# Splitting the ScalarE copies of the transposed K and Q out of PSUM into two scheduled halves

A Trainium2 kernel in raw Bass, reviewed for correctness before it was run.

## The reference

~~~python
import numpy as np
import jax
import jax.numpy as jnp
def _softmax(x, axis=-1):
    return jax.nn.softmax(x, axis=axis)
def _gelu(x):
    return jax.nn.gelu(x, approximate=True)
def _silu(x):
    return jax.nn.silu(x)
def _sigmoid(x):
    return jax.nn.sigmoid(x)
def _layernorm(x, axis=-1, eps=1e-05):
    m = jnp.mean(x, axis=axis, keepdims=True)
    v = jnp.var(x, axis=axis, keepdims=True)
    return (x - m) / jnp.sqrt(v + eps)
def _scatter_add(tgt, idx, src, axis=0):
    return tgt.at[idx].add(src)
def _segment_sum(src, seg, n):
    return jax.ops.segment_sum(src, seg, n)
kernel_name = 'mk_seq_postln_d1_jaxref_r8_65ff3b'
def setup_inputs(seed: int=0):
    np.random.seed(seed)
    _w = jnp.asarray
    def _L0_attn_setup():
        import jax, jax.numpy as jnp
        import numpy as np
        B, S, H, HS, BLK = (4, 512, 16, 128, 64)
        D = HS // H
        key = jax.random.key(seed)
        ks = jax.random.split(key, 7)
        s = np.float32(1.0 / np.sqrt(HS))
        return {'hidden_states': jax.random.normal(ks[0], (B, S, HS), jnp.float32), 'Wq': jax.random.normal(ks[1], (HS, HS), jnp.float32) * s, 'bq': jax.random.normal(ks[2], (HS,), jnp.float32) * s, 'Wk': jax.random.normal(ks[3], (HS, HS), jnp.float32) * s, 'bk': jax.random.normal(ks[4], (HS,), jnp.float32) * s, 'Wv': jax.random.normal(ks[5], (HS, HS), jnp.float32) * s, 'bv': jax.random.normal(ks[6], (HS,), jnp.float32) * s}
    _L0_attn_in = _L0_attn_setup()
    def _L0_ffn_setup():
        import jax, jax.numpy as jnp
        import numpy as np
        B, S, H, NH, E, F = (4, 128, 128, 16, 8, 512)
        D = H // NH
        EPS = 1e-05
        def _layernorm(x, g, b):
            mu = jnp.mean(x, axis=-1, keepdims=True)
            var = jnp.var(x, axis=-1, keepdims=True)
            return (x - mu) * jax.lax.rsqrt(var + EPS) * g + b
        key = jax.random.key(seed)
        ks = jax.random.split(key, 16)
        s = 0.02
        return {'x': jax.random.normal(ks[0], (B, S, H), jnp.float32), 'ln1_g': jnp.ones((H,), jnp.float32), 'ln1_b': jnp.zeros((H,), jnp.float32), 'ln2_g': jnp.ones((H,), jnp.float32), 'ln2_b': jnp.zeros((H,), jnp.float32), 'wq': jax.random.normal(ks[1], (H, H), jnp.float32) * s, 'bq': jnp.zeros((H,), jnp.float32), 'wk': jax.random.normal(ks[2], (H, H), jnp.float32) * s, 'bk': jnp.zeros((H,), jnp.float32), 'wv': jax.random.normal(ks[3], (H, H), jnp.float32) * s, 'bv': jnp.zeros((H,), jnp.float32), 'wo': jax.random.normal(ks[4], (H, H), jnp.float32) * s, 'bo': jnp.zeros((H,), jnp.float32), 'gate_w': jax.random.normal(ks[5], (H, E), jnp.float32) * s, 'gate_b': jnp.zeros((E,), jnp.float32), 'w1': jax.random.normal(ks[6], (E, H, F), jnp.float32) * s, 'b1': jnp.zeros((E, F), jnp.float32), 'w2': jax.random.normal(ks[7], (E, F, H), jnp.float32) * s, 'b2': jnp.zeros((E, H), jnp.float32)}
    _L0_ffn_in = _L0_ffn_setup()
    _d = {'L0_attn_hidden_states': _L0_attn_in['hidden_states'], 'L0_attn_Wq': _L0_attn_in['Wq'], 'L0_attn_bq': _L0_attn_in['bq'], 'L0_attn_Wk': _L0_attn_in['Wk'], 'L0_attn_bk': _L0_attn_in['bk'], 'L0_attn_Wv': _L0_attn_in['Wv'], 'L0_attn_bv': _L0_attn_in['bv'], 'L0_ffn_ln1_g': _L0_ffn_in['ln1_g'], 'L0_ffn_ln1_b': _L0_ffn_in['ln1_b'], 'L0_ffn_ln2_g': _L0_ffn_in['ln2_g'], 'L0_ffn_ln2_b': _L0_ffn_in['ln2_b'], 'L0_ffn_wq': _L0_ffn_in['wq'], 'L0_ffn_bq': _L0_ffn_in['bq'], 'L0_ffn_wk': _L0_ffn_in['wk'], 'L0_ffn_bk': _L0_ffn_in['bk'], 'L0_ffn_wv': _L0_ffn_in['wv'], 'L0_ffn_bv': _L0_ffn_in['bv'], 'L0_ffn_wo': _L0_ffn_in['wo'], 'L0_ffn_bo': _L0_ffn_in['bo'], 'L0_ffn_gate_w': _L0_ffn_in['gate_w'], 'L0_ffn_gate_b': _L0_ffn_in['gate_b'], 'L0_ffn_w1': _L0_ffn_in['w1'], 'L0_ffn_b1': _L0_ffn_in['b1'], 'L0_ffn_w2': _L0_ffn_in['w2'], 'L0_ffn_b2': _L0_ffn_in['b2']}
    _x0 = _d['L0_attn_hidden_states']
    _d['L0_attn_hidden_states'] = jax.random.normal(jax.random.fold_in(jax.random.key(seed), 1), (2, 1024, 128), dtype=_x0.dtype)
    del _x0
    return _d
def reference(L0_attn_hidden_states, L0_attn_Wq, L0_attn_bq, L0_attn_Wk, L0_attn_bk, L0_attn_Wv, L0_attn_bv, L0_ffn_ln1_g, L0_ffn_ln1_b, L0_ffn_ln2_g, L0_ffn_ln2_b, L0_ffn_wq, L0_ffn_bq, L0_ffn_wk, L0_ffn_bk, L0_ffn_wv, L0_ffn_bv, L0_ffn_wo, L0_ffn_bo, L0_ffn_gate_w, L0_ffn_gate_b, L0_ffn_w1, L0_ffn_b1, L0_ffn_w2, L0_ffn_b2):
    def _L0_attn_ref(hidden_states, Wq, bq, Wk, bk, Wv, bv):
        import jax, jax.numpy as jnp
        import numpy as np
        B, S, H, HS, BLK = (4, 512, 16, 128, 64)
        D = HS // H
        b, m, _ = hidden_states.shape
        h, d, wm = (H, D, BLK)
        wn = wm
        nb = m // wm
        scale = np.float32(1.0 / np.sqrt(d))
        def heads(x):
            return x.reshape(b, m, h, d).transpose(0, 2, 1, 3)
        q = heads(hidden_states @ Wq.T + bq)
        k = heads(hidden_states @ Wk.T + bk)
        v = heads(hidden_states @ Wv.T + bv)
        qb = q.reshape(b, h, nb, wm, d)
        kb = k.reshape(b, h, nb, wn, d)
        vb = v.reshape(b, h, nb, wn, d)
        def attend(qx, kx, vx):
            scores = jnp.einsum('bhqd,bhkd->bhqk', qx, kx) * scale
            return jnp.einsum('bhqk,bhkd->bhqd', jax.nn.softmax(scores, axis=-1), vx)
        first_ctx = attend(qb[:, :, 0], k, v)[:, :, None]
        k2 = jnp.concatenate([kb[:, :, 0], kb[:, :, 1], kb[:, :, 2], kb[:, :, -1]], axis=2)
        v2 = jnp.concatenate([vb[:, :, 0], vb[:, :, 1], vb[:, :, 2], vb[:, :, -1]], axis=2)
        second_ctx = attend(qb[:, :, 1], k2, v2)[:, :, None]
        exp_k = jnp.concatenate([kb[:, :, 1:-3], kb[:, :, 2:-2], kb[:, :, 3:-1]], axis=3)
        exp_v = jnp.concatenate([vb[:, :, 1:-3], vb[:, :, 2:-2], vb[:, :, 3:-1]], axis=3)
        mq = qb[:, :, 2:-2]
        inner = jnp.einsum('bhlqd,bhlkd->bhlqk', mq, exp_k) * scale
        first_band = jnp.einsum('bhlqd,bhkd->bhlqk', mq, kb[:, :, 0]) * scale
        last_band = jnp.einsum('bhlqd,bhkd->bhlqk', mq, kb[:, :, -1]) * scale
        band = jnp.concatenate([first_band, inner, last_band], axis=-1)
        aw = jax.nn.softmax(band, axis=-1)
        mid_ctx = jnp.einsum('bhlqk,bhlkd->bhlqd', aw[..., wn:4 * wn], exp_v)
        mid_ctx = mid_ctx + jnp.einsum('bhlqk,bhkd->bhlqd', aw[..., :wn], vb[:, :, 0])
        mid_ctx = mid_ctx + jnp.einsum('bhlqk,bhkd->bhlqd', aw[..., -wn:], vb[:, :, -1])
        k3 = jnp.concatenate([kb[:, :, 0], kb[:, :, -3], kb[:, :, -2], kb[:, :, -1]], axis=2)
        v3 = jnp.concatenate([vb[:, :, 0], vb[:, :, -3], vb[:, :, -2], vb[:, :, -1]], axis=2)
        second_last_ctx = attend(qb[:, :, -2], k3, v3)[:, :, None]
        last_ctx = attend(qb[:, :, -1], k, v)[:, :, None]
        ctx = jnp.concatenate([first_ctx, second_ctx, mid_ctx, second_last_ctx, last_ctx], axis=2)
        return ctx.reshape(b, h, m, d).transpose(0, 2, 1, 3).reshape(b, m, h * d)
    def _L0_ffn_ref(x, ln1_g, ln1_b, ln2_g, ln2_b, wq, bq, wk, bk, wv, bv, wo, bo, gate_w, gate_b, w1, b1, w2, b2):
        import jax, jax.numpy as jnp
        import numpy as np
        B, S, H, NH, E, F = (4, 128, 128, 16, 8, 512)
        D = H // NH
        EPS = 1e-05
        def _layernorm(x, g, b):
            mu = jnp.mean(x, axis=-1, keepdims=True)
            var = jnp.var(x, axis=-1, keepdims=True)
            return (x - mu) * jax.lax.rsqrt(var + EPS) * g + b
        b, s, h = x.shape
        hn = _layernorm(x, ln1_g, ln1_b)
        q = (hn @ wq + bq).reshape(b, s, NH, D).transpose(0, 2, 1, 3)
        k = (hn @ wk + bk).reshape(b, s, NH, D).transpose(0, 2, 1, 3)
        v = (hn @ wv + bv).reshape(b, s, NH, D).transpose(0, 2, 1, 3)
        scores = jnp.einsum('bhqd,bhkd->bhqk', q, k) / jnp.sqrt(jnp.float32(D))
        attn = jax.nn.softmax(scores, axis=-1)
        o = jnp.einsum('bhqk,bhkd->bhqd', attn, v)
        o = o.transpose(0, 2, 1, 3).reshape(b, s, h)
        x = x + (o @ wo + bo)
        hn2 = _layernorm(x, ln2_g, ln2_b).reshape(-1, h)
        logits = hn2 @ gate_w + gate_b
        idx = jnp.argmax(logits, axis=-1)
        mid = jax.nn.relu(jnp.einsum('th,ehf->etf', hn2, w1) + b1[:, None, :])
        y = jnp.einsum('etf,efh->eth', mid, w2) + b2[:, None, :]
        moe = y[idx, jnp.arange(hn2.shape[0])]
        return x + moe.reshape(b, s, h)
    x = L0_attn_hidden_states
    x = _layernorm(x + _L0_attn_ref(x, L0_attn_Wq, L0_attn_bq, L0_attn_Wk, L0_attn_bk, L0_attn_Wv, L0_attn_bv), axis=-1)
    x = _layernorm(x + _L0_ffn_ref(x, L0_ffn_ln1_g, L0_ffn_ln1_b, L0_ffn_ln2_g, L0_ffn_ln2_b, L0_ffn_wq, L0_ffn_bq, L0_ffn_wk, L0_ffn_bk, L0_ffn_wv, L0_ffn_bv, L0_ffn_wo, L0_ffn_bo, L0_ffn_gate_w, L0_ffn_gate_b, L0_ffn_w1, L0_ffn_b1, L0_ffn_w2, L0_ffn_b2), axis=-1)
    return x
_drawn_inputs = setup_inputs
def setup_inputs(seed=0):
    import zlib
    import numpy as np
    out = dict(_drawn_inputs(seed))
    spreads = {'L0_ffn_ln1_g': (1.0, 0.6),
     'L0_ffn_ln1_b': (0.0, 0.8),
     'L0_ffn_ln2_g': (1.0, 0.2),
     'L0_ffn_ln2_b': (0.0, 0.429),
     'L0_ffn_bq': (0.0, 0.8),
     'L0_ffn_bk': (0.0, 0.8),
     'L0_ffn_bv': (0.0, 0.514),
     'L0_ffn_bo': (0.0, 0.1),
     'L0_ffn_gate_b': (0.0, 0.1),
     'L0_ffn_b1': (0.0, 0.532),
     'L0_ffn_b2': (0.0, 0.1)}
    factors = {'L0_attn_bq': 4.509,
     'L0_attn_bk': 8.0,
     'L0_ffn_wq': 8.0,
     'L0_ffn_wk': 8.0,
     'L0_ffn_wv': 7.449,
     'L0_ffn_wo': 3.544}
    for name, (base, spread) in spreads.items():
        noise = np.random.default_rng([zlib.crc32(name.encode()), seed]).standard_normal(out[name].shape)
        drawn = base * np.exp(spread * noise) if base else spread * noise
        out[name] = jnp.asarray(drawn.astype(out[name].dtype))
    for name, factor in factors.items():
        out[name] = (out[name] * factor).astype(out[name].dtype)
    return out
~~~

## The kernel before

This version passed the check below.

Parts that the change does not touch are left out, as marked.

~~~python
from contextlib import ExitStack
import numpy as np
import concourse.bass as bass
from concourse import mybir
ALU = mybir.AluOpType
ACT = mybir.ActivationFunctionType
AX_X = mybir.AxisListType.X
F32 = mybir.dt.float32
I32 = mybir.dt.int32
BF16 = mybir.dt.bfloat16
P = 128
B, SEQ, HS = 2, 1024, 128
H, D = 16, 8
BLK = 64
TT = SEQ // P
G = B * TT
E, F = 8, 512
FC = F // P
PAIRS = H // 2
UNITS = B * PAIRS
SLOTS = G + E
UB = 4
ROW = HS + 1
ROUND = 4
MOE_ORDER = [("w1", 0), ("w1", 1), ("w1", 2), ("w2", 0), ("w1", 3), ("w2", 1), ("w2", 2), ("w2", 3)]
W2_AT, B2_AT, B1_AT = F, F + FC * HS, F + FC * HS + HS
WEXP = B1_AT + FC
SLOT = 64
MROW = 6 * D
SCALE = float(np.float32(1.0 / np.sqrt(D)))
EPS = 1e-5
ROOT_STEPS = 3
HI, MID, LO = (0, 0), (3, 1), (5, 2)
AGAIN = ((0, 1, 0), (0, 2, 0), (0, 4, 3), (1, 3, 0), (1, 5, 0), (1, 4, 1))
def block_col(i):
    return BLK * {0: 0, SEQ // BLK - 1: 1, 1: SEQ // BLK - 1}.get(i, i)
def mm(bank, rows, col, left, right):
    return dict(bank=bank, rows=rows, col=col, left=left, right=right)
ALL, LOW, UPP = (0, P), (0, BLK), (BLK, P)
class Layer:
    pass
def full_layer():
    L = Layer()
# ... lines 44 to 59 left out
    L.kinds = ["full"]
    L.at = dict(MT=2, OT=9, K=14, Q=7, V=16)
    L.lead, L.cut, L.late = 12, 142, dict(K=7, V=5)
    return L
def block_layer():
    L = Layer()
# ... lines 66 to 105 left out
                v = [(h, 0, e, (i * P, P), "full", t, 0) for i, t in enumerate(ts)]
                n = 512
            elif kind == 2:
                mms = [mm(0, ALL, 0, (0, P), (P, 512))]
                v = [(h, 0, e, (0, 384), "full", 0, P), (h, 1, e, (384, P), "full", 0, 0)]
                n = 512
            elif kind == 3:
                mms = [mm(0, ALL, 0, (0, P), (640, 384)),
                       mm(0, LOW, 384, (block_col(14), BLK), (t7, BLK)),
                       mm(0, UPP, 384, (block_col(13), BLK), (t7, BLK)),
                       mm(0, LOW, 448, (block_col(2), BLK), (t7 + BLK, BLK)),
                       mm(0, UPP, 448, (block_col(1), BLK), (t7 + BLK, BLK))]
                v = [(h, 1, e, (0, 384), "full", 0, P),
                     (h, 1, e, (384, BLK), "low", TT - 1, 384), (h, 1, e, (384, BLK), "upp", t6, 384),
                     (h, 1, e, (448, BLK), "low", t1, 448), (h, 1, e, (448, BLK), "upp", TT - 1, 448)]
                n = 512
            elif kind == 4:
                mms = [mm(0, ALL, (j - 1) * P, (j * P, P), (j * P, P)) for j in range(1, 5)]
                v = [(h, j // 4, e, ((j - 1) * P, P), "full", j, j % 4 * P) for j in range(1, 5)]
                n = 512
            else:
                mms = [mm(0, ALL, (j - 5) * P, (j * P, P), (j * P, P)) for j in (5, 6)]
                v = [(h, 1, e, ((j - 5) * P, P), "full", j, j % 4 * P) for j in (5, 6)]
                for j in range(1, 5):
                    mms += single(j, 256 + (j - 1) * BLK)
                    v += single_v(h, e, j, 256 + (j - 1) * BLK)
                n = 512
            tiles.append(dict(n=n, mms=[(h, m) for m in mms]))
            per_head.append(v)
        for a, b in zip(*per_head):
            group["mms"] += [a, b]
        groups.append(group)
    mms, per_head = [], []
    for h in range(2):
        v = []
        for j in (5, 6):
            col = h * P + (j - 5) * BLK
            mms += [(h, m) for m in single(j, col)]
            v += single_v(h, 12, j, col)
        per_head.append(v)
    tiles.append(dict(n=2 * P, mms=mms))
    groups.append(dict(last=12, mms=[x for pair in zip(*per_head) for x in pair]))
    L.exp_tiles, L.av_groups = tiles, groups
    L.ring = len(tiles)
    L.av_slot = [2 * g + 3 for g in range(6)] + [14]
    L.kinds = ["full", "low", "upp"]
    L.at = dict(MT=3, OT=5, K=7, Q=4, V=8)
    L.lead, L.cut, L.late = 10, 20, dict(K=4, V=2)
    return L
def mark_ends(L):
    flat = [(g, i, m[:2]) for g, gr in enumerate(L.av_groups) for i, m in enumerate(gr["mms"])]
    first, last = {}, {}
    for g, i, key in flat:
        first.setdefault(key, (g, i))
        last[key] = (g, i)
    for g, gr in enumerate(L.av_groups):
        gr["mms"] = [m + (first[m[:2]] == (g, i), last[m[:2]] == (g, i)) for i, m in enumerate(gr["mms"])]
    return L
def unit_acts(L, li):
    S, acts = L.slots, []
    for u in range(UNITS):
        acts += [(u * S + e, 0, "EXP", u, e) for e in range(len(L.exp_tiles))]
        t0 = (u - 1) * S - L.lead
        acts += [(t0 + s, 1, "MAX", u, m) for m, s in enumerate(L.max_slot)]
        acts += [(u * S + s, 2, "AV", u, g) for g, s in enumerate(L.av_slot)]
        acts += [(u * S + L.av_slot[-1], 3, "OE", u, 0)]
        acts += [(t0 + S + L.at["MT"], 4, "MT", u, 0), ((u + 1) * S + L.at["OT"], 5, "OT", u, 0)]
        acts += [((u - 1) * S + L.at["V"], 8, "V", u, 0)]
        acts += [(t0 - L.at["K"], 6, "K", u, 0), (t0 - L.at["Q"], 7, "Q", u, 0)]
    return [(t, p, kind, li, u, k) for t, p, kind, u, k in acts]
QKV_STEPS = [("XT", 0, 0), ("XT", 1, 2)] + [("PJ", t, 3 + t) for t in range(TT)] + \
    [("PART", (0, 0), 8), ("PART", (0, 1), 9), ("PART", (1, 0), 11), ("PART", (0, 2), 12), ("LO", (0, 0), 14),
     ("LO", (0, 1), 15), ("PART", (1, 1), 13), ("PART", (1, 2), 16), ("LO", (1, 0), 18), ("LO", (1, 1), 19)]
NORM_STEPS = [("RES", 0, 0)] + [("SUM", (0, i), 2 + i) for i in range(TT // 2)] + [("ROOT", 0, 5)] + \
    [("SCALE", (0, i), 8 + i) for i in range(TT // 2)] + [("SUM", (1, i), 10 + i) for i in range(TT // 2)] + \
    [("ROOT", 1, 14)] + [("SCALE", (1, i), 16 + i) for i in range(TT // 2)] + [("AFFINE", 0, 18), ("AFFINE", 1, 19)]
POST_STEPS = [("CT", 0, 0), ("CT", 1, 2), ("WO", 0, 4), ("WO", 1, 6)] + \
    [("SUM", (0, i), 8 + i) for i in range(TT // 2)] + [("ROOT", 0, 12)] + \
    [("SCALE", (0, i), 14 + i) for i in range(TT // 2)] + [("AFFINE", 0, 16), ("AFFINE", 1, 18), ("NT", 0, 20),
                                                           ("NT", 1, 22), ("GATE", 0, 24)]
def between(steps, li, b, t0, pace):
    return [(t0 + pace * t, 9, kind, li, b, k) for kind, k, t in steps]
def plan(layers):
    A, F = layers
    RA, RF = 4, 3
    t_f = UNITS * A.slots * RA + 40
    acts = [(RA * a[0],) + a[1:] for a in unit_acts(A, 0)]
    acts += [(t_f + RF * a[0],) + a[1:] for a in unit_acts(F, 1)]
    acts += between(QKV_STEPS, 0, 1, -12 * RA, 6)
    half = PAIRS * A.slots * RA
    acts += between(NORM_STEPS, 1, 0, half + 20 * RA, 4)
    acts += between(QKV_STEPS, 1, 0, half + 40 * RA, 5)
    acts += between(NORM_STEPS, 1, 1, t_f + 12 * RF, 10)
    acts += between(QKV_STEPS, 1, 1, t_f + 80 * RF, 9)
    acts += between(POST_STEPS, 2, 0, t_f + (UNITS - 1) * F.slots * RF - 16 * RF, 5)
    acts += between(POST_STEPS, 2, 1, t_f + (UNITS + 2) * F.slots * RF, 1)
    acts.sort()
    for kind in ("K", "Q", "MAX", "MT", "EXP", "AV", "OE", "OT", "V"):
        mine = [a[3:] for a in acts if a[2] == kind]
        assert mine == sorted(mine)
    shared, before = {}, None
    for _, _, kind, li, u, k in acts:
        if kind in ("K", "Q", "MT", "OT", "XT", "PJ", "CT", "WO", "NT", "GATE"):
            shared[kind, li, u, k] = before
            before = (kind, li, u, k)
    parts, start, rounds = [], -10 ** 9, 2
    for L, r, t0 in ((A, RA, 0), (F, RF, t_f)):
        lo, span = t0 + r * L.cut, r * UB * L.slots
        parts.append((start, lo, 0))
        body = [a for a in acts if lo <= a[0] < lo + span]
        for i in range(1, rounds):
            again = [(t + i * span, p, kind, li, u + i * UB, x) for t, p, kind, li, u, x in body]
            assert again == [a for a in acts if lo + i * span <= a[0] < lo + (i + 1) * span]
            first = [a[2:] for a in body if a[2:] in shared][0]
            assert shared[first][0] == shared[again[[a[2:] for a in body].index(first)][2:]][0]
        parts.append((lo, lo + span, rounds))
        start = lo + rounds * span
    parts.append((start, 10 ** 9, 0))
    return [([a[2:] for a in acts if lo <= a[0] < hi], rounds) for lo, hi, rounds in parts], shared
def build(nc, x, Wq, bq, Wk, bk, Wv, bv, ln1_g, ln1_b, ln2_g, ln2_b, fwq, fbq, fwk, fbk, fwv, fbv, fwo, fbo,
          gate_w, gate_b, w1, b1, w2, b2, out):
    LAYERS = [mark_ends(block_layer()), mark_ends(full_layer())]
    PARTS, SHARED = plan(LAYERS)
    with ExitStack() as ctx:
        def sb(name, shape, dt=F32):
            return ctx.enter_context(nc.sbuf_tensor(name, shape, dt))
        def pb(name, shape, dt=F32):
            return ctx.enter_context(nc.psum_tensor(name, shape, dt))
        def sem(name):
            return ctx.enter_context(nc.semaphore(name))
        X = sb("X", [P, G, HS])
        X1 = sb("X1", [P, G, HS])
        CTX = sb("CTX", [P, TT, B, H * D])
        XT = sb("XT", [P, G * P])
        QKV = sb("QKV", [P, G, 2 * HS])
        VST = sb("VST", [P, TT, B, H * D])
        QK = sb("QK", [P, 2, TT, B, H, SLOT], BF16)
        WQKV = sb("WQKV", [P, 3 * HS])
        WF = sb("WF", [P, 3 * HS])
        BIAS = sb("BIAS", [P, 2, 3 * HS])
        WO = sb("WO", [P, HS])
        GW = sb("GW", [P, E])
        ROWS = sb("ROWS", [P, 5, HS])
        GB = sb("GB", [P, E])
        B1R = sb("B1R", [E * FC, P])
        IDF = sb("IDF", [P, P])
        IDB = sb("IDB", [P, P], BF16)
        QT = [sb(f"QT{i}", [P, SEQ], BF16) for i in range(UB)]
        KT = [sb(f"KT{i}", [P, 2, SEQ], BF16) for i in range(UB)]
        VB = [sb(f"VB{i}", [P, 3, TT, 2, 32]) for i in range(2)]
        PR = sb("PR", [P, 13, 512])
        NM = [sb(f"NM{i}", [P, 2 * TT]) for i in range(2)]
        NR = [sb(f"NR{i}", [P, 2 * TT]) for i in range(2)]
        MS = [sb(f"MS{i}", [P, 2, 3, TT], BF16) for i in range(2)]
        MT = [sb(f"MT{i}", [6 * TT, P], BF16) for i in range(2)]
        OS = sb("OS", [P, 512])
        WRAW = OS[:, 0:3 * HS].rearrange("p (i c) -> p i c", i=3)
        RS = sb("RS", [P, 2 * TT])
        ST = sb("ST", [P, G, 6])
        MV = sb("MV", [P, G, 2])
        VE = sb("VE", [P, G])
        SD = sb("SD", [P, G])
        RD = sb("RD", [P, G])
        NR2 = sb("NR2", [P, G])
        LG = sb("LG", [P, G, E])
        LE = sb("LE", [P, G, E])
        LM = sb("LM", [P, G])
        OH = sb("OH", [P, G, E])
        RANK = sb("RANK", [P, E])
        PREF = sb("PREF", [P, G, E])
        CUM = [sb(f"CUM{i}", [P, G, E]) for i in range(2)]
        TOT = sb("TOT", [P, G, E])
        TL = sb("TL", [P, E])
        EN = [sb(f"EN{i}", [P, E]) for i in range(2)]
        S128 = sb("S128", [P, E])
        POSF = sb("POSF", [P, G])
        POS = sb("POS", [P, G], mybir.dt.uint32)
        EJF = sb("EJF", [P, SLOTS])
        EJ = sb("EJ", [P, SLOTS], mybir.dt.int32)
        CMP = sb("CMP", [P, SLOTS, E])
        JC = sb("JC", [P, SLOTS])
        KC = sb("KC", [P, G])
        TRI = sb("TRI", [P, P])
        ONES = sb("ONES", [P, P])
        free = QK[:].rearrange("p w t b h s -> p (w t b h s)").bitcast(F32)
        WA = free[:, 0:E * WEXP].rearrange("p (e w) -> p e w", e=E)
        o = E * WEXP
        XSB = free[:, o:o + SLOTS * ROW].rearrange("p (s n) -> p s n", n=ROW)
        o += SLOTS * ROW
        WC = [free[:, o + i * WEXP:o + (i + 1) * WEXP] for i in range(3)] + \
            [PR[:, 0:3, :].rearrange("p a b -> p (a b)")[:, 0:WEXP]]
        o += 3 * WEXP
        YT = [free[:, o + i * HS:o + (i + 1) * HS] for i in range(ROUND)]
        HT = [PR[:, i, :] for i in (3, 4, 5, 12)]
        XST = PR[:, 6:6 + SLOTS // 4, :].rearrange("p a b -> p (a b)")
        IDS = sb("IDS", [P, SLOTS], mybir.dt.uint32)
        SPARE = sb("SPARE", [P, ROUND])
        ID1 = [sb(f"ID1{i}", [P, 1], mybir.dt.uint32) for i in range(ROUND)]
        MOE = CTX[:].rearrange("p t b c -> p (t b) c")
        ZERO = PR[:].rearrange("p a b -> p (a b)")[:, 0:8 * ROW]
        XS = nc.dram_tensor("sorted_rows", (SLOTS * P, ROW), F32).ap()
        YS = nc.dram_tensor("results", (ROUND * P + G * P, HS), F32).ap()
        HN2 = QKV[:].rearrange("p g c -> p (g c)")[:, 0:G * ROW].rearrange("p (g c) -> p g c", g=G)
        PM = [pb(f"PM{i}", [P, 1024]) for i in range(2)]
        PE = [pb(f"PE{i}", [P, 512]) for i in range(2)]
        PO = pb("PO", [P, 512])
        PX = pb("PX", [P, 512])
        PXB = PX[:].bitcast(BF16)
        YB = [PE[0][:, 0:HS], PE[1][:, 0:HS], PM[0][:, 0:HS], PM[0][:, 512:512 + HS]]
        TB = [PX, PO, PM[1][:, 512:1024], PM[1][:, 0:512]]
        PMR = [PM[i // 2][:, 512 * (i % 2):512 * (i % 2) + 512] for i in range(4)]
        s_x = [sem(f"s_x{b}") for b in range(B)]; s_w = sem("s_w"); s_b = sem("s_b"); s_ktz = sem("s_ktz"); s_small = sem("s_small"); s_out = sem("s_out")
        s_ident = sem("s_ident"); s_init = sem("s_init"); s_const = sem("s_const"); s_rank = sem("s_rank")
        s_wt = sem("s_wt"); s_wready = sem("s_wready"); s_bscaled = sem("s_bscaled")
        s_src = sem("s_src")
        s_xt = sem("s_xt"); s_xte = sem("s_xte")
        s_proj = sem("s_proj"); s_proje = sem("s_proje")
        s_part = sem("s_part"); s_rem = [sem(f"s_rem{b}") for b in range(B)]
        s_parts = [sem(f"s_parts{b}") for b in range(B)]
        s_trans = sem("s_trans"); s_qk = sem("s_qk"); s_k1 = sem("s_k1")
        s_maxmm = sem("s_maxmm"); s_max = sem("s_max"); s_split = sem("s_split")
        s_mt = sem("s_mt"); s_mte = sem("s_mte"); s_mrow = sem("s_mrow")
        s_sc = sem("s_sc"); s_exp = sem("s_exp"); s_v = sem("s_v")
        s_av = sem("s_av"); s_oe = sem("s_oe"); s_ot = sem("s_ot"); s_rs = sem("s_rs"); s_ctx = sem("s_ctx")
        s_dve = sem("s_dve")
        s_var = sem("s_var"); s_std = sem("s_std"); s_stat = sem("s_stat"); s_norm = sem("s_norm")
        s_res = sem("s_res"); s_newton = sem("s_newton"); s_ln = sem("s_ln"); s_aff = sem("s_aff")
        s_wo = sem("s_wo"); s_woe = sem("s_woe"); s_lg = sem("s_lg"); s_gate = sem("s_gate"); s_oh = sem("s_oh")
        s_count = sem("s_count"); s_pos = sem("s_pos"); s_zero = sem("s_zero"); s_zeroed = sem("s_zeroed")
        s_tri = sem("s_tri"); s_jc = sem("s_jc"); s_we = sem("s_we"); s_scat = sem("s_scat"); s_xs = [sem(f"s_xs{i}") for i in range(SLOTS // 8)]
        s_wc = sem("s_wc"); s_h = sem("s_h"); s_hte = sem("s_hte"); s_ids = sem("s_ids")
        s_y = sem("s_y"); s_ye = sem("s_ye"); s_id = sem("s_id")
        s_back = [sem(f"s_back{i}") for i in range(ROUND)]; s_moe = [sem(f"s_moe{b}") for b in range(B)]
        s_fin = sem("s_fin")
        NCONST = 3 * TT + E
        NX = [len(L.exp_tiles) for L in LAYERS]
        NMX = [len(L.max_steps) for L in LAYERS]
        NAV = [len(L.av_groups) for L in LAYERS]
        BX = [0, UNITS * NX[0]]
        BM = [0, UNITS * NMX[0]]
        BA = [0, UNITS * NAV[0]]
        BU = [0, UNITS]
        def wait(eng, s, value):
            if not (isinstance(value, int) and value <= 0):
                eng.wait_ge(s, value)
        def run(eng, do):
            for acts, rounds in PARTS:
                if not rounds:
                    for kind, li, u, k in acts:
                        do(kind, li, u, u, k)
                else:
                    with eng.Fori(0, rounds) as r:
                        for kind, li, u, k in acts:
                            do(kind, li, u, r * UB + u, k)
        def part(w, t0, b, place):
            return QK[:, w, t0:t0 + 4, b, :, place * D:(place + 1) * D]
        def rest(q, w):
            return QKV[:, 4 * q:4 * q + 4, w * HS:(w + 1) * HS].rearrange("p t (h d) -> p t h d", d=D)
        PART_ORDER = {0: [(0, 0), (1, 0), (0, 2), (1, 2)]}
        for b_ in (1, 2, 3):
            PART_ORDER[b_] = [k for kind, k, _ in QKV_STEPS if kind == "PART" and k[1] in (0, 2)]
        def part_count(li, b, k):
            return 2 * (4 * (2 * li + b) + PART_ORDER[2 * li + b].index(k) + 1)
        def root_steps(eng, ops, s, before, v, y, t):
            for i in range(ROOT_STEPS):
                for j, ins in enumerate((lambda: ops.tensor_tensor(t, y, y, ALU.mult),
                                         lambda: ops.tensor_tensor(t, t, v, ALU.mult),
                                         lambda: ops.tensor_scalar(t, t, -0.5, 1.5, ALU.mult, ALU.add),
                                         lambda: ops.tensor_tensor(y, y, t, ALU.mult))):
                    ins().then_inc(s, 1)
                    eng.wait_ge(s, before + 4 * i + j + 1)
        def exp_bank(li, u0, u, k):
            if li == 1 and isinstance(u, int) and u == UNITS - 1:
                return ([PE[0][:], PE[1][:]] + PMR)[k % 6]
            return PE[(u0 * NX[li] + k) % 2][:]
        def post_count(kind, u, k):
            return 8 + 4 * u + (2 if kind == "NT" else 0) + k + 1
        def kt_free(eng, li, u):
            if isinstance(u, int) and u < UB:
                wait(eng, s_sc, BX[li] + (u - UB + 1) * NX[0])
            else:
                eng.wait_ge(s_sc, BX[li] + (u - UB + 1) * NX[li])
        block = ctx.enter_context(nc.Block())
        @block.sync
        def _(sp):
            for i, w in enumerate((Wq, Wk, Wv)):
                sp.dma_start(WRAW[:, i, :], w[:, :]).then_inc(s_w, 16)
            def load_x(b):
# ... lines 394 to 415 left out
            def do(kind, li, u0, u, k):
                if kind == "MT":
                    sp.wait_ge(s_mte, BU[li] + u + 1)
                    for h in range(2):
                        row = h * SLOT + MROW
                        sp.dma_start(QT[u0 % UB][row:row + 3, :].rearrange("s (t q) -> s t q", t=TT),
                                     MT[u0 % 2][h * 3 * TT:(h + 1) * 3 * TT, :]).then_inc(s_mrow, 16)
            run(sp, do)
            sp.wait_ge(s_trans, 4 * UNITS)
            sp.dma_start(WA[:, :, 0:F], w1.rearrange("e h f -> h e f")).then_inc(s_we, 16)
            for c in range(FC):
# ... lines 427 to 436 left out
            for b in range(B):
                sp.dma_start(MOE[:, b * TT:(b + 1) * TT, :],
                             YS[ROUND * P + b * SEQ:ROUND * P + (b + 1) * SEQ, :].rearrange("(t p) n -> p t n", p=P)).then_inc(s_moe[b], 16)
            for b in range(B):
                g = b * TT
# ... lines 442 to 449 left out
        def _(pool):
# ... lines 451 to 453 left out
            for t in (IDF, IDB):
                nc.gpsimd.affine_select(out=t[:], in_=t[:], compare_op=ALU.not_equal, fill=1.0, base=0,
                                        pattern=[[-1, P]], channel_multiplier=1).then_inc(s_ident, 1)
            for i in range(UB):
                nc.gpsimd.memset(KT[i][:], 0.0).then_inc(s_ktz, 1)
            nc.gpsimd.memset(ONES[:], 1.0).then_inc(s_tri, 1)
            nc.gpsimd.memset(TRI[:], 1.0).then_inc(s_tri, 1)
# ... lines 461 to 477 left out
            def do(kind, li, u0, u, k):
                L = LAYERS[li] if li < 2 else None
# ... lines 480 to 527 left out
                    pool.wait_ge(s_split, c + 1)
                    nc.gpsimd.tensor_tensor(r3, a3, m[:, :, 0, :], ALU.subtract).then_inc(s_split, 1)
                    pool.wait_ge(s_split, c + 2)
                    pool.nop(nofuse=True)
                    nc.gpsimd.tensor_copy(m[:, :, 1, :], r3).then_inc(s_split, 1)
                    pool.wait_ge(s_split, c + 3)
                    nc.gpsimd.tensor_tensor(m[:, :, 2, :], r3, m[:, :, 1, :], ALU.subtract).then_inc(s_split, 1)
            run(pool, do)
            pool.wait_ge(s_pos, 2)
            pool.wait_ge(s_zeroed, 16 * (SLOTS // 8))
            for g in range(G):
                pool.indirect_dma_start(out=XS, out_offset=bass.IndirectOffsetOnAxis(ap=POS[:, g:g + 1], axis=0),
                                        in_=HN2[:, g, :], in_offset=None).then_inc(s_scat, 16)
            for i in range(ROUND):
                nc.gpsimd.tensor_copy(ID1[i][:], SPARE[:, i:i + 1]).then_inc(s_id, 1)
            pool.wait_ge(s_id, ROUND)
            for i in range(ROUND):
                pool.indirect_dma_start(out=YS, out_offset=bass.IndirectOffsetOnAxis(ap=ID1[i][:], axis=0),
                                        in_=TRI[:], in_offset=None).then_inc(s_back[i], 16)
            pool.wait_ge(s_ids, 1)
            with pool.Fori(0, SLOTS // ROUND) as r:
                for i in range(ROUND):
                    n = r * ROUND + i
                    pool.wait_ge(s_back[i], r * 16 + 16)
                    pool.nop(nofuse=True)
                    nc.gpsimd.tensor_copy(ID1[i][:], IDS[:, bass.ds(n, 1)]).then_inc(s_id, 1)
                    pool.wait_ge(s_id, n + ROUND + 1)
                    pool.wait_ge(s_ye, n + ROUND + 1)
                    pool.nop(nofuse=True)
                    pool.indirect_dma_start(out=YS, out_offset=bass.IndirectOffsetOnAxis(ap=ID1[i][:], axis=0),
                                            in_=YT[i], in_offset=None).then_inc(s_back[i], 16)
        @block.scalar
        def _(act):
            act.wait_ge(s_wt, 3)
            nc.scalar.mul(WQKV[:, 0:HS], PX[:, 0:HS], SCALE).then_inc(s_wready, 1)
            nc.scalar.copy(WQKV[:, HS:3 * HS], PX[:, HS:3 * HS]).then_inc(s_wready, 1)
            act.wait_ge(s_b, 16 * 6)
            for i in range(2):
                nc.scalar.mul(BIAS[:, i, 0:HS], BIAS[:, i, 0:HS], SCALE).then_inc(s_bscaled, 1)
            def parts(li, b, half, k):
                q, t0 = 2 * b + half, 4 * half
                if k == 0:
                    act.wait_ge(s_proje, 2 * (G * li + 4 * q + 4))
                else:
                    act.wait_ge(s_rem[b], 4 * li + 2 * half + 2)
                for w in range(2):
                    nc.scalar.copy(part(w, t0, b, (HI, MID)[k // 2][w]), rest(q, w)).then_inc(s_part, 1)
            def transposed(n, q):
                act.wait_ge(s_xt, n + 1)
                nc.scalar.copy(XT[:, q * 512:(q + 1) * 512], (PE[n] if n < 2 else PX)[:]).then_inc(s_xte, 1)
            for q in range(2):
                transposed(q, q)
            for k in (0, 2):
                for q in range(2):
                    parts(0, 0, q, k)
            act.wait_ge(s_small, 16 * 12)
            nc.scalar.mul(WF[:, 0:HS], WF[:, 0:HS], SCALE).then_inc(s_wready, 1)
            def do(kind, li, u0, u, k):
                L = LAYERS[li] if li < 2 else None
                if kind == "XT":
                    transposed(4 * li + 2 * u + k, 2 * u + k)
                if kind in ("CT", "NT"):
                    transposed(post_count(kind, u, k) - 1, 2 * u + k)
                if kind == "K":
                    if li == 0 and isinstance(u, int) and u == 0:
                        act.wait_ge(s_ktz, UB)
                    kt_free(act, li, u)
                    act.wait_ge(s_trans, 2 * BU[li] + 2 * u + 1)
                    nc.scalar.copy(KT[u0 % UB][0:SLOT, 0, :], PXB[0:SLOT, :]).then_inc(s_qk, 1)
                if kind == "PART" and k[1] in (0, 2):
                    parts(li, u, *k)
                if kind == "Q":
                    act.wait_ge(s_trans, 2 * BU[li] + 2 * u + 2)
                    nc.scalar.copy(QT[u0 % UB][:], PXB).then_inc(s_qk, 1)
                if kind == "EXP":
                    n = L.exp_tiles[k]["n"]
                    count = BX[li] + u * NX[li] + k
                    act.wait_ge(s_sc, count + 1)
                    e = k - L.ring
                    du = 0
                    while e < 0:
                        e += NX[li]
                        du -= 1
                    g = [i for i, gr in enumerate(L.av_groups) if gr["last"] >= e][0]
                    if li == 1 and isinstance(u, int) and u + du < 0:
                        act.wait_ge(s_av, BA[1] - NAV[0] + [i for i, gr in enumerate(LAYERS[0].av_groups)
                                                            if gr["last"] >= k][0] + 1)
                    elif not isinstance(u, int) or u + du >= 0:
                        act.wait_ge(s_av, BA[li] + (u + du) * NAV[li] + g + 1)
                    nc.scalar.activation(PR[:, k % L.ring, 0:n], exp_bank(li, u0, u, k)[:, 0:n],
                                         ACT.Exp).then_inc(s_exp, 1)
            act.wait_ge(s_zeroed, 16 * (SLOTS // 8))
            run(act, do)
            act.wait_ge(s_wt, 4)
            nc.scalar.copy(WA[:, :, B1_AT:WEXP], PM[0][:, 0:E * FC].rearrange("p (e c) -> p e c", e=E)).then_inc(s_wready, 1)
            for q in range(SLOTS // 4):
                act.wait_ge(s_xt, 16 + q + 1)
                nc.scalar.copy(XST[:, q * 512:(q + 1) * 512], PE[q % 2][:]).then_inc(s_xte, 1)
            act.wait_ge(s_pos, 3)
            act.wait_ge(s_wready, 4)
            act.wait_ge(s_we, 16 * (2 + FC))
            with act.Fori(0, SLOTS // ROUND) as r:
                for i in range(ROUND):
                    n = r * ROUND + i
                    e = act.value_load(EJ[0:1, bass.ds(n, 1)], min_val=0, max_val=E - 1)
                    act.wait_ge(s_ye, n + 1)
                    act.nop(nofuse=True)
                    nc.scalar.copy(WC[i].unsqueeze(1), WA[:, bass.ds(e, 1), :]).then_inc(s_wc, 1)
        @block.vector
        def _(dve):
            chain = [0]
            def link(ins):
                chain[0] += 1
                ins.then_inc(s_dve, 1)
                dve.wait_ge(s_dve, chain[0])
            def step(ins):
                chain[0] += 1
                ins.then_inc(s_dve, 1)
            nc.vector.memset(ZERO, 0.0).then_inc(s_zero, 1)
            for w in range(2):
                for t in range(TT):
                    nc.vector.memset(QK[:, w, t, :, :, MROW:SLOT], 0.0).then_inc(s_const, 1)
            dve.wait_ge(s_const, 2 * TT)
            for t in range(TT):
                nc.vector.memset(QK[:, 1, t, :, :, MROW:MROW + 3], 1.0).then_inc(s_const, 1)
            for e in range(E):
                nc.vector.memset(RANK[:, e:e + 1], float(E - e)).then_inc(s_const, 1)
            dve.wait_ge(s_const, NCONST)
            def projected(li, g, ps):
                bias = BIAS[:, li, :]
                b, t = divmod(g, TT)
                dve.wait_ge(s_proj, G * li + g + 1)
                if g % TT == 0 and li == 1:
                    dve.wait_ge(s_v, 3 * PAIRS * (b + 1))
                nc.vector.tensor_tensor(QKV[:, g, :], ps[:, 0:2 * HS], bias[:, 0:2 * HS], ALU.add).then_inc(s_proje, 1)
                nc.vector.tensor_tensor(VST[:, t, b, :], ps[:, 2 * HS:3 * HS], bias[:, 2 * HS:3 * HS],
                                        ALU.add).then_inc(s_proje, 1)
            def last_parts(li, b, half, w):
                q, t0 = 2 * b + half, 4 * half
                dve.wait_ge(s_rem[b], 4 * li + 2 * half + 2)
                dve.wait_ge(s_part, part_count(li, b, (half, 2)))
                nc.vector.tensor_tensor(part(w, t0, b, LO[w]), rest(q, w), part(w, t0, b, MID[w]),
                                        ALU.subtract).then_inc(s_parts[b], 1)
                for to, of in [a[1:] for a in AGAIN if a[0] == w]:
                    nc.vector.tensor_copy(part(w, t0, b, to), part(w, t0, b, of)).then_inc(s_parts[b], 1)
            def root_guess(v, y, t):
                link(nc.vector.tensor_scalar(t.bitcast(I32), v.bitcast(I32), 1, None, ALU.logical_shift_right))
# ... lines 675 to 707 left out
            def do(kind, li, u0, u, k):
                L = LAYERS[li] if li < 2 else None
# ... lines 710 to 763 left out
                if kind == "K":
                    if li == 0 and isinstance(u, int) and u == 0:
                        dve.wait_ge(s_ktz, UB)
                    kt_free(dve, li, u)
                    dve.wait_ge(s_trans, 2 * BU[li] + 2 * u + 1)
                    nc.vector.tensor_copy(KT[u0 % UB][SLOT:P, 1, :], PXB[SLOT:P, :]).then_inc(s_k1, 1)
                if kind == "MAX":
                    st = L.max_steps[k]
# ... lines 772 to 783 left out
                if kind == "MT":
                    dve.wait_ge(s_mt, BU[li] + u + 1)
                    wait(dve, s_mrow, 32 * (BU[li] + u - 1))
                    nc.vector.tensor_copy(MT[u0 % 2][:], PXB[0:6 * TT, 0:P]).then_inc(s_mte, 1)
                if kind == "OE":
                    dve.wait_ge(s_av, BA[li] + (u + 1) * NAV[li])
# ... lines 790 to 880 left out
        def _(pe):
# ... lines 882 to 901 left out
            def shared_free(kind, li, u0, u, k):
# ... lines 903 to 921 left out
                if k2 == "K":
                    pe.wait_ge(s_k1, BU[l2] + v + 1)
                s, value = {"K": (s_qk, 2 * (BU[l2] + v) + 1), "Q": (s_qk, 2 * (BU[l2] + v) + 2),
                            "MT": (s_mte, BU[l2] + v + 1), "OT": (s_ctx, 2 * (BU[l2] + v + 1))}[k2]
                pe.wait_ge(s, value)
            def do(kind, li, u0, u, k):
                L = LAYERS[li] if li < 2 else None
                q, kt, vb = QT[u0 % UB], KT[u0 % UB], VB[u0 % 2]
                if kind == "XT":
                    if li == 0:
# ... lines 932 to 966 left out
                if kind in ("K", "Q"):
# ... lines 968 to 972 left out
                    if u0 == 0:
                        pe.wait_ge(s_ktz, UB)
                        pe.wait_ge(s_const, NCONST)
                    for t in range(TT):
                        src = QK[:, w, t, :, :, :].rearrange("p b h s -> p (b h s)")[:, bass.ds(u * P, P)]
                        ins = pe.transpose(PXB[:, t * P:(t + 1) * P], src, IDB[:])
                    ins.then_inc(s_trans, 1)
                if kind == "MAX":
                    st = L.max_steps[k]
                    pm = PM[(u0 * NMX[li] + k) % 2]
                    if k == 0:
                        pe.wait_ge(s_qk, 2 * (BU[li] + u + 1))
                        pe.wait_ge(s_k1, BU[li] + u + 1)
                    count = BM[li] + u * NMX[li] + k
                    wait(pe, s_max, count - 1)
# ... lines 988 to 1022 left out
                if kind == "MT":
                    shared_free(kind, li, u0, u, k)
                    pe.wait_ge(s_split, 4 * (BU[li] + u + 1))
                    pe.nop(nofuse=True)
                    pe.transpose(PXB[0:6 * TT, 0:P], MS[u0 % 2][:].rearrange("p h s t -> p (h s t)"),
                                 IDB[:]).then_inc(s_mt, 1)
                if kind == "OT":
# ... lines 1030 to 1073 left out
_INS = ['hidden_states', 'Wq', 'bq', 'Wk', 'bk', 'Wv', 'bv']
_FFN = ['ln1_g', 'ln1_b', 'ln2_g', 'ln2_b', 'wq', 'bq', 'wk', 'bk', 'wv', 'bv', 'wo', 'bo', 'gate_w', 'gate_b',
        'w1', 'b1', 'w2', 'b2']
_NAMES = ['L0_attn_' + n for n in _INS] + ['L0_ffn_' + n for n in _FFN]
def kernel(**inputs):
# ... lines 1079 to 1084 left out
    for name in _NAMES:
        a = _np.ascontiguousarray(inputs[name])
        arrays[f"in_{name}_dram"] = a
        args.append(nc.dram_tensor(f"in_{name}_dram", a.shape, _mybir.dt.from_np(a.dtype), kind="ExternalInput").ap())
    args.append(nc.dram_tensor("out_0_dram", (B, SEQ, HS), F32, kind="ExternalOutput").ap())
# ... lines 1090 to 1093 left out
~~~

## The change

ScalarE's evacuation of each unit's transposed K and Q from PX is cut into two 512-column copies. The second half becomes its own act, `K2` or `Q2`, one slot after the first, so an exponential can run between the halves and wait for only half a copy. The second half raises `s_qk`, so TensorE's existing waits still mean that the whole operand has arrived; the first half raises a new semaphore, `s_q1`.

~~~diff
--- before.py
+++ after.py
@@ -170,9 +170,9 @@
         acts += [(u * S + s, 2, "AV", u, g) for g, s in enumerate(L.av_slot)]
         acts += [(u * S + L.av_slot[-1], 3, "OE", u, 0)]
         acts += [(t0 + S + L.at["MT"], 4, "MT", u, 0), ((u + 1) * S + L.at["OT"], 5, "OT", u, 0)]
         acts += [((u - 1) * S + L.at["V"], 8, "V", u, 0)]
-        acts += [(t0 - L.at["K"], 6, "K", u, 0), (t0 - L.at["Q"], 7, "Q", u, 0)]
+        acts += [(t0 - L.at[kind[0]] + dt, 6, kind, u, 0) for kind, dt in (("K", 0), ("K2", 1), ("Q", 0), ("Q2", 1))]
     return [(t, p, kind, li, u, k) for t, p, kind, u, k in acts]
 QKV_STEPS = [("XT", 0, 0), ("XT", 1, 2)] + [("PJ", t, 3 + t) for t in range(TT)] + \
     [("PART", (0, 0), 8), ("PART", (0, 1), 9), ("PART", (1, 0), 11), ("PART", (0, 2), 12), ("LO", (0, 0), 14),
      ("LO", (0, 1), 15), ("PART", (1, 1), 13), ("PART", (1, 2), 16), ("LO", (1, 0), 18), ("LO", (1, 1), 19)]
@@ -321,9 +321,9 @@
         s_xt = sem("s_xt"); s_xte = sem("s_xte")
         s_proj = sem("s_proj"); s_proje = sem("s_proje")
         s_part = sem("s_part"); s_rem = [sem(f"s_rem{b}") for b in range(B)]
         s_parts = [sem(f"s_parts{b}") for b in range(B)]
-        s_trans = sem("s_trans"); s_qk = sem("s_qk"); s_k1 = sem("s_k1")
+        s_trans = sem("s_trans"); s_qk = sem("s_qk"); s_q1 = sem("s_q1"); s_k1 = sem("s_k1")
         s_maxmm = sem("s_maxmm"); s_max = sem("s_max"); s_split = sem("s_split")
         s_mt = sem("s_mt"); s_mte = sem("s_mte"); s_mrow = sem("s_mrow")
         s_sc = sem("s_sc"); s_exp = sem("s_exp"); s_v = sem("s_v")
         s_av = sem("s_av"); s_oe = sem("s_oe"); s_ot = sem("s_ot"); s_rs = sem("s_rs"); s_ctx = sem("s_ctx")
@@ -592,14 +592,18 @@
                     if li == 0 and isinstance(u, int) and u == 0:
                         act.wait_ge(s_ktz, UB)
                     kt_free(act, li, u)
                     act.wait_ge(s_trans, 2 * BU[li] + 2 * u + 1)
-                    nc.scalar.copy(KT[u0 % UB][0:SLOT, 0, :], PXB[0:SLOT, :]).then_inc(s_qk, 1)
+                    nc.scalar.copy(KT[u0 % UB][0:SLOT, 0, 0:512], PXB[0:SLOT, 0:512]).then_inc(s_q1, 1)
+                if kind == "K2":
+                    nc.scalar.copy(KT[u0 % UB][0:SLOT, 0, 512:SEQ], PXB[0:SLOT, 512:SEQ]).then_inc(s_qk, 1)
                 if kind == "PART" and k[1] in (0, 2):
                     parts(li, u, *k)
                 if kind == "Q":
                     act.wait_ge(s_trans, 2 * BU[li] + 2 * u + 2)
-                    nc.scalar.copy(QT[u0 % UB][:], PXB).then_inc(s_qk, 1)
+                    nc.scalar.copy(QT[u0 % UB][:, 0:512], PXB[:, 0:512]).then_inc(s_q1, 1)
+                if kind == "Q2":
+                    nc.scalar.copy(QT[u0 % UB][:, 512:SEQ], PXB[:, 512:SEQ]).then_inc(s_qk, 1)
                 if kind == "EXP":
                     n = L.exp_tiles[k]["n"]
                     count = BX[li] + u * NX[li] + k
                     act.wait_ge(s_sc, count + 1)
~~~

## The check

The check is the build for the chip, then a run in the instruction-level simulator with its race detector on. The run must end, and the outputs must be finite and agree with the reference within bounds. The ways it can end:

A. it passes
B. a data race: two accesses to the same memory (SBUF, PSUM or DRAM) that nothing orders, a PSUM bank conflict among them
C. a semaphore race: a wait that different increments can meet, or an increment or clear that is not ordered with a wait and can change what the wait sees
D. deadlock or hang: instructions wait on each other for ever, whether the build finds the cycle, the simulator stops, or the run times out
E. NaN or inf turns up in an output or on the way
F. wrong values: finite, but they differ from the reference by more than the check allows
G. a read of memory that was never written or still holds another tile's data, or an access out of bounds
H. the build refuses the kernel: no space, an operand or instruction that the hardware rules do not allow, or a check of the builder such as low-precision accumulation
I. the chip stops the program with an error

## The review, before the run

**Semaphore counts.** `s_qk` still rises twice per unit, now from `K2` and `Q2`. The waits `2 * (BU[li] + u + 1)` in MAX and `2 * (BU[l2] + v) + 1` in `shared_free` keep their meaning. Nobody waits on `s_q1`. The first half is covered because ScalarE is a strict FIFO (the Trainium skill, "PSUM — Partial Sum Buffer"), so the second half's increment follows the first half's write. Some risk remains that the detector disagrees. One more semaphore, at about 81, is no problem.

**Shapes and tiles.** Columns 0:512 and 512:SEQ together cover the old copy, with the same partitions and dtype. `K2` and `Q2` index with `u0 % UB`, so a half that falls on the other side of a loop cut still picks the same buffer. With S = 32 in the full layer, `Q` at slot 141 and `Q2` at slot 142 (`cut`) are such a case, and it is sound.

**plan().** The new kinds are not in `shared`. The shift assertions see the same pattern in each round. Changing `Q` from priority 7 to 6 reorders nothing. DVE still copies partitions 64 to 127 at `K` and raises `s_k1`.

**Overwriting PX.** The next user of PX waits for the previous one through `shared_free`. For a previous `K` that wait is `s_k1` plus `s_qk`, which now comes from `K2`. Data is therefore safe. The cost is that TensorE stands at that wait until ScalarE has gone through everything it has between `K` and `K2`.

**Order of waits between K and K2.** This place deserves the least trust. `K2` lies at the next slot with priority 6, and that slot's `EXP` has priority 0. ScalarE's order is therefore `K`, `EXP`, `K2`. That `EXP` waits on `s_sc`, which TensorE raises at its own `EXP` act. If a PX user falls after `K` and before that `EXP`, TensorE waits there for `K2`, and ScalarE waits for an `EXP` that TensorE has not reached.

MT and OT fall on slot boundaries with priorities 4 and 5, after `EXP`, so they are harmless. The `between` steps run on a finer clock:

- The block layer has 13 exponential tiles (six groups of two, plus one), so S is taken as 13. One slot is 4 time units.
- `half` = 8·13·4 = 416. `between(QKV_STEPS, 1, 0, half + 40 * RA, 5)` starts at 576, so PJ falls at 591, 596, 601, 606, 611, 616, 621 and 626.
- `K` of unit 14 is at 4·(13·13 − 10 − 7) = 608, and its `K2` is at 612. PJ number 4, at 611, lies between them.
- TensorE's order is `K`(608), PJ(611), `EXP`(612). PJ's predecessor in `shared` is `K` of unit 14, so it waits for `s_qk` ≥ 29.
- ScalarE's order is `K`(608), `EXP`(612, unit 11, tile 10), `K2`(612). That `EXP` needs `s_sc` ≥ 154, and TensorE has raised 153.

Neither side can move. DVE and Pool cannot help, because only `K2` raises `s_qk` to 29. `Q` of unit 14 (620 to 624) has PJ at 621 inside it in the same way. The old code had one copy and no `EXP` inside the window, so PJ's wait was always met.

The result hardly depends on the assumed S. With 14, XT at relative time 170 falls inside a `Q` window of 168 to 172. With 15, PJ at 185 falls inside a `Q` window of 184 to 188. With 16, PJ at 190 falls inside 188 to 192.

Other windows are clear. In the first part of the block layer, PJ at −12 and at 0 sorts after `K2` and `Q2`. In the full layer (S = 32), `K` of unit 5 is at 306 to 309 with PJ at 303 and 312. `Q` there ends at 330, ahead of PJ at priority 9. The hang would come after the first loop, in straight-line code.

What could save it is hidden TensorE code that issues scores ahead of their act, or a PJ that does not use `shared_free`. Its presence in `shared` speaks against the second.

**Numerics.** Nothing changes.

Chances: A 7%, B 4%, C 1%, D 85%, E 0.5%, F 1%, G 0.5%, H 1%, I 0%.

Forecast: D

## The result

The version deadlocked.

~~~text
DeadlockException: Deadlock detected!
simulate(): machine quiescent with 18 timeline(s) still parked — deadlock:
  core 0 I-132: parked on SemWait { wait: SyncWait { sync_type: semaphore, id: 132, ant_name: Some("s_mte"), wait_mode: sem_ge_imm, wait_value: Some(14), wait_reg: None }, receive_overhead_ns: 0 }
  core 0 I-2018: parked on SemWait { wait: SyncWait { sync_type: semaphore, id: 134, ant_name: Some("s_sc"), wait_mode: sem_ge_imm, wait_value: Some(154), wait_reg: None }, receive_overhead_ns: 4 }
  core 0 I-4741: parked on SemWait { wait: SyncWait { sync_type: semaphore, id: 117, ant_name: Some("s_proj"), wait_mode: sem_ge_imm, wait_value: Some(21), wait_reg: None }, receive_overhead_ns: 7 }
  core 0 I-4742: parked on DeviceAcquire { device: Engine { engine: DVE, component: WAIT_STAGE }, role: OTHER, parts: DeviceParts { mask: 65535, mode: 0 } }
  core 0 I-4744: parked on DeviceAcquire { device: Engine { engine: DVE, component: WAIT_STAGE }, role: OTHER, parts: DeviceParts { mask: 65535, mode: 0 } }
  core 0 I-4746: parked on DeviceAcquire { device: Engine { engine: DVE, component: WAIT_STAGE }, role: OTHER, parts: DeviceParts { mask: 65535, mode: 0 } }
  core 0 I-4747: parked on DeviceAcquire { device: Engine { engine: DVE, component: WAIT_STAGE }, role: OTHER, parts: DeviceParts { mask: 65535, mode: 0 } }
  core 0 I-4749: parked on DeviceAcquire { device: Engine { engine: DVE, component: WAIT_STAGE }, role: OTHER, parts: DeviceParts { mask: 65535, mode: 0 } }
  core 0 I-4751: parked on DeviceAcquire { device: Engine { engine: DVE, component: WAIT_STAGE }, role: OTHER, parts: DeviceParts { mask: 65535, mode: 0 } }
  core 0 I-4752: parked on DeviceAcquire { device: Engine { engine: DVE, component: WAIT_STAGE }, role: OTHER, parts: DeviceParts { mask: 65535, mode: 0 } }
  core 0 I-4754: parked on DeviceAcquire { device: Engine { engine: DVE, component: WAIT_STAGE }, role: OTHER, parts: DeviceParts { mask: 65535, mode: 0 } }
  core 0 I-720: parked on SemWait { wait: SyncWait { sync_type: semaphore, id: 119, ant_name: Some("s_part"), wait_mode: sem_ge_imm, wait_value: Some(18), wait_reg: None }, receive_overhead_ns: 35 }
  core 0 I-721: parked on DeviceAcquire { device: Engine { engine: Pool, component: WAIT_STAGE }, role: OTHER, parts: DeviceParts { mask: 65535, mode: 0 } }
  core 0 I-723: parked on DeviceAcquire { device: Engine { engine: Pool, component: WAIT_STAGE }, role: OTHER, parts: DeviceParts { mask: 65535, mode: 0 } }
  core 0 I-9206: parked on SemWait { wait: SyncWait {
~~~

## The repair

A later version passed the same check. Against the failing version:

~~~diff
--- before.py
+++ after.py
@@ -165,19 +165,19 @@
     S, acts = L.slots, []
     for u in range(UNITS):
         acts += [(u * S + e, 0, "EXP", u, e) for e in range(len(L.exp_tiles))]
         t0 = (u - 1) * S - L.lead
         acts += [(t0 + s, 1, "MAX", u, m) for m, s in enumerate(L.max_slot)]
         acts += [(u * S + s, 2, "AV", u, g) for g, s in enumerate(L.av_slot)]
         acts += [(u * S + L.av_slot[-1], 3, "OE", u, 0)]
         acts += [(t0 + S + L.at["MT"], 4, "MT", u, 0), ((u + 1) * S + L.at["OT"], 5, "OT", u, 0)]
         acts += [((u - 1) * S + L.at["V"], 8, "V", u, 0)]
-        acts += [(t0 - L.at[kind[0]] + dt, 6, kind, u, 0) for kind, dt in (("K", 0), ("K2", 1), ("Q", 0), ("Q2", 1))]
+        acts += [(t0 - L.at[kind[0]] + dt, -1 if dt else 6 if kind == "K" else 7, kind, u, 0) for kind, dt in (("K", 0), ("K2", 1), ("Q", 0), ("Q2", 1))]
     return [(t, p, kind, li, u, k) for t, p, kind, u, k in acts]
 QKV_STEPS = [("XT", 0, 0), ("XT", 1, 2)] + [("PJ", t, 3 + t) for t in range(TT)] + \
     [("PART", (0, 0), 8), ("PART", (0, 1), 9), ("PART", (1, 0), 11), ("PART", (0, 2), 12), ("LO", (0, 0), 14),
      ("LO", (0, 1), 15), ("PART", (1, 1), 13), ("PART", (1, 2), 16), ("LO", (1, 0), 18), ("LO", (1, 1), 19)]
 NORM_STEPS = [("RES", 0, 0)] + [("SUM", (0, i), 2 + i) for i in range(TT // 2)] + [("ROOT", 0, 5)] + \
     [("SCALE", (0, i), 8 + i) for i in range(TT // 2)] + [("SUM", (1, i), 10 + i) for i in range(TT // 2)] + \
     [("ROOT", 1, 14)] + [("SCALE", (1, i), 16 + i) for i in range(TT // 2)] + [("AFFINE", 0, 18), ("AFFINE", 1, 19)]
 POST_STEPS = [("CT", 0, 0), ("CT", 1, 2), ("WO", 0, 4), ("WO", 1, 6)] + \
     [("SUM", (0, i), 8 + i) for i in range(TT // 2)] + [("ROOT", 0, 12)] + \
~~~

## Why

**The fault.** The change moves the raise of `s_qk` from the act `K` to a new act one slot later, through `("K2", 1)` with priority 6. At that slot `EXP` has priority 0, so an `EXP` now stands before `K2` in ScalarE's order. A TensorE act that uses PX can come earlier than that `EXP` and need `K2`.

**Engine orders.** Take 13 slots per unit in the block layer, at 4 time units each.
- `K` of unit 14 is at 4·(13·13 − 10 − 7) = 608 and its `K2` is at 612.
- `between(QKV_STEPS, 1, 0, half + 40 * RA, 5)` starts at 416 + 160 = 576, so PJ 4 is at 576 + 5·7 = 611.
- TensorE's order is `K` (608), PJ 4 (611), `EXP` (612).
- ScalarE's order is `K` (608), `EXP` (612), `K2` (612).

**The cycle.** On TensorE, PJ 4 stands before the scores of the `EXP` act. Its predecessor in `shared` is `K` of unit 14, so by `(s_qk, 2 * (BU[l2] + v) + 1)` it needs `s_qk` ≥ 29. On ScalarE, the `EXP` stands before `K2`, which alone raises `s_qk` to 29. That `EXP` needs `s_sc` to reach 11·13 + 10 + 1 = 154, which TensorE raises only after PJ 4. Each engine waits for an instruction that the other holds behind its own wait.

**The message agrees.**
- I-2018 waits for `s_sc` at 154, which is unit 11, tile 10.
- I-4741 waits for `s_proj` at 21. With `G * li + g + 1` and G = 16 this is layer 1, g = 4, so PJ 3 finished and PJ 4 did not.
- I-720 waits for `s_part` at 18, the first `PART` of layer 1 (`part_count` gives 2·(8 + 0 + 1)). ScalarE would run it at 616.
- I-132 waits for `s_mte` at 14, the `MT` of unit 13, which lies at 648.
- The `DeviceAcquire` entries queue behind those waits.

In the version before the change one copy at 608 raised `s_qk`, with no `EXP` ahead of it that needed PJ 4.

**The repair.** The expression `-1 if dt else ...` gives `K2` and `Q2` priority −1, so each comes before the `EXP` of its slot. ScalarE's order becomes `K` (608), `K2` (612), `EXP` (612), and PJ 4's wait can be met. `Q2` needed the same: `Q` of unit 14 spans 620 to 624 with PJ 6 at 621. This cures the cycle at its source, since no wait was removed or weakened.

Giving `Q` priority 7 again has nothing to do with the cure. Within one layer the `K` and `Q` of a unit lie 3 or 7 slots apart by `L.at`, and nothing else has priority 6 or 7. The new semaphore `s_q1` plays no part either.

The repair has a price: within one layer's clock no `EXP` runs between the halves any more. Whether two short copies then gain anything over one is not run.

**Not settled.** The printed message breaks off at I-9206 before its semaphore, so that this is TensorE and that it waits on `s_qk` is inferred. The value 13 for `L.slots` is in omitted lines, but 21 and 154 together fit it. Around the start of layer 1 the two layers' clocks overlap, and an `EXP` of layer 0 may still fall between halves of layer 1. The passing run covers that timetable, and no printed assertion guards another.

## On a chip

The chip would hang as well: the cycle lies in the kernel's own semaphore waits, and the printed code shows no other increment that could release either side. It rests on the printed order of acts and on the Trainium skill, "Debugging Trainium Hangs", which lists an unsatisfiable set of semaphore waits among the causes of a hang. No run on a chip is shown.

## The review in hindsight

The review found the fault and chose the right letter. The deciding step was to write down the two engines' orders side by side, "`K`(608), PJ(611), `EXP`(612)" against "`K`(608), `EXP`(612, unit 11, tile 10), `K2`(612)", with real times from `unit_acts` and `QKV_STEPS`. The value it gave, "That `EXP` needs `s_sc` ≥ 154", and PJ number 4 both appear in the tool's message, the latter as `s_proj` at 21. It took 13 slots as an assumption and said so, and it tried other values.

One claim went further than its working: "Other windows are clear." It worked out the start of the block layer and one stretch of the full layer, but not the hand-over, where layer 0 runs on a clock of 4 and layer 1 on a clock of 3. With the 32 slots it assumed, `K` of layer 1, unit 0 would span 698 to 701, with an `EXP` of layer 0 at 700. No shared-bank act found there comes ahead of that `EXP`, so the forecast did not suffer.

## What to carry to other kernels

When a copy that frees a shared bank is split into two scheduled parts, the last part carries the release, and everything its engine does in between delays it. List for both engines what lies between the parts, and check that no wait there needs, directly or through a third engine, an act the other engine places after its own wait for the release. Include acts that run on a finer clock than the slots, because equal increment totals say nothing about order.
